# A change to a kernel

A Trainium2 kernel in raw Bass. Each change is traced through the code before it is run; then its result is given, and at the end why.

## The inputs

From the reference program:

~~~python
kernel_name = 'mk_flamingo_gated_d2_seqx_r8_1cd242'
~~~

The reference program's inputs, by name, type and shape:

~~~text
x: float32 [32, 128, 128]
ctx_1024: float32 [32, 77, 128]
g_xattn: float32 [2]
g_ffn: float32 [2]
L0_xattn_wq: float32 [128, 1024]
L0_xattn_wk: float32 [128, 1024]
L0_xattn_wv: float32 [128, 1024]
L0_xattn_wo: float32 [1024, 128]
L0_xattn_bo: float32 [128]
L0_xattn_w1: float32 [128, 512]
L0_xattn_b1: float32 [512]
L0_xattn_w2: float32 [512, 128]
L0_xattn_b2: float32 [128]
L0_xattn_ln1_g: float32 [128]
L0_xattn_ln1_b: float32 [128]
L0_xattn_ln2_g: float32 [128]
L0_xattn_ln2_b: float32 [128]
L0_ffn_gate_w: float32 [64, 128]
L0_ffn_gate_bias: float32 [64]
L0_ffn_Wg: float32 [64, 88, 128]
L0_ffn_Wu: float32 [64, 88, 128]
L0_ffn_Wd: float32 [64, 128, 88]
L0_ffn_Sg: float32 [176, 128]
L0_ffn_Su: float32 [176, 128]
L0_ffn_Sd: float32 [128, 176]
L1_xattn_Wq: float32 [32, 128]
L1_xattn_bq: float32 [32]
L1_xattn_Wk: float32 [32, 128]
L1_xattn_bk: float32 [32]
L1_xattn_Wv: float32 [128, 128]
L1_xattn_bv: float32 [128]
L1_ffn_scale: float32 [128]
L1_ffn_gate_w: float32 [16, 128]
L1_ffn_gate_b: float32 [16]
L1_ffn_mlp1_w: float32 [16, 256, 128]
L1_ffn_mlp1_b: float32 [16, 256]
L1_ffn_mlp2_w: float32 [16, 128, 128]
L1_ffn_mlp2_b: float32 [16, 128]
~~~

## The kernel

This version passes the check below. Parts that the changes do not touch are left out, as marked.

~~~python
import math
from contextlib import ExitStack
import numpy as np
import concourse.bass as bass
from concourse import mybir
F32 = mybir.dt.float32
BF16 = mybir.dt.bfloat16
I32 = mybir.dt.int32
U32 = mybir.dt.uint32
ALU = mybir.AluOpType
ACT = mybir.ActivationFunctionType
AX_X = mybir.AxisListType.X
P = 128
D = 128
B = 32
NC_CTX = 77
H, DH = 16, 64
INNER = H * DH
MLP = 512
E, NG, EI = 64, 8, 88
TOPK, TOPG = 8, 4
# ... lines 22 to 24 left out
CHUNKS = 2
TC = B // CHUNKS
G = 4
GC = TC // G
# ... lines 29 to 31 left out
BIG = 65536.0
# ... lines 33 to 36 left out
R_LN1G, R_LN1B, R_BO, R_B2, R_BV, R_GBIAS, R_GB1, R_END = 0, 128, 256, 384, 512, 640, 704, 720
C_ID, C_UP, C_LOW, C_STEP, C_SLOT, C_HOT, C_END = 0, 128, 256, 320, 336, 338, 338 + E1 * P
class Steps:
    def __init__(self, sem, eng):
        self.sem, self.eng, self.base, self.k = sem, eng, 0, 0
    def done(self, ins):
        ins.then_inc(self.sem, 1)
        self.k += 1
    def wait(self):
        self.eng.wait_ge(self.sem, self.base + self.k)
    def step(self, ins):
        self.done(ins)
        self.wait()
    def loop(self, lo, hi, body, per):
        start = self.base + self.k
        with self.eng.Fori(lo, hi) as i:
            self.base, self.k = (i - lo) * per + start, 0
            body(i)
            assert self.k == per, self.k
        self.base, self.k = start + (hi - lo) * per, 0
def build(nc, a):
    one = lambda i: bass.ds(i, 1)
    ctx = ExitStack()
    with ctx:
        def sb(name, shape, dt=F32):
            return ctx.enter_context(nc.sbuf_tensor("sb_" + name, shape, dt))
        def sem(name):
            return ctx.enter_context(nc.semaphore(name))
        X = sb("X", [P, B, D])
        Yf = sb("Y", [P, B * D])
        Y = Yf[:, :].rearrange("p (b d) -> p b d", b=B)
        XR = sb("XR", [P, TC, ROW])
        WGU = sb("WGU", [P, E, 2 * EI])
        RW_ = sb("RW", [P, E * D])
        WD = RW_[0:EI, :].rearrange("p (e d) -> p e d", e=E)
        CTX = RW_[0:NC_CTX, 0:B * D].rearrange("p (b d) -> p b d", b=B)
        WVT = RW_[0:DH, B * D:B * D + H * D].rearrange("p (h d) -> p h d", h=H)
        WO = RW_[0:DH, B * D + H * D:B * D + 2 * H * D].rearrange("p (h d) -> p h d", h=H)
        AW = sb("AW", [P, 4096])
        WQ, WK = AW[:, 0:1024], AW[:, 1024:2048]
        WH = AW[:, 2048:4096].rearrange("p (h d) -> p h d", h=H)
        A1 = sb("A1", [P, 7 * 1024])
        RT5 = sb("RT5", [P, 5 * 1024])
        W1 = sb("W1", [P, MLP])
        W2 = sb("W2", [P, MLP])
        VEC = sb("VEC", [P, V_END])
        ROWS = sb("ROWS", [P, R_END])
        CON = sb("CON", [P, C_HOT])
        TG = sb("TG", [P, 4])
        GWT = sb("GWT", [P, E])
        SGW = sb("SGW", [P, 4, EI])
        SDW = sb("SDW", [EI, 2, D])
        UPB = sb("UPB", [P, P], BF16)
        ONB = sb("ONB", [P, P], BF16)
        SELB = sb("SELB", [P, TC, E], BF16)
        CSB = sb("CSB", [P, TC, E], BF16)
        POS = sb("POS", [P, B * TOPK], U32)
        TE = sb("TE", [P, CHUNKS, 2], I32)
        TER = sb("TER", [1, CHUNKS * SLOTS], I32)
# ... lines 96 to 102 stand in the diff
        PS = ctx.enter_context(nc.psum_tensor("PS", [P, 8, 512], F32))
        ID = CON[:, C_ID:C_ID + P]
        SQQ, SQK, QN, KN, QT, PB, GB = (A1[:, 1024 * i:1024 * (i + 1)] for i in range(7))
        ZC, VN = RT5[0:NC_CTX, 1024:1024 + D], RT5[0:NC_CTX, 1152:1152 + D]
        QNT, KNT = RT5[:, 1280:1280 + D], RT5[:, 1408:1408 + NC_CTX]
# ... lines 108 to 113 left out
        RS, RC, RA, RB, RK = (RT5[:, 1024 * i:1024 * (i + 1)] for i in range(5))
# ... lines 115 to 128 left out
        CG = AW[0:NC_CTX, 0:512].rearrange("p (t n) -> p t n", t=G)
        CT = AW[:, 512:512 + G * NC_CTX]
        KP = AW[0:QK, 1024:1024 + G * NC_CTX]
        VP = AW[0:NC_CTX, 1536:2048].rearrange("p (t n) -> p t n", t=G)
        QP = AW[0:QK, 2048:2560]
        ZS = AW[0:NC_CTX, 2560:3072]
# ... lines 135 to 156 left out
        dstep, astep = sem("dve_step"), sem("act_step")
        gates, wh_mm, wh_ok = sem("gates"), sem("wh_mm"), sem("wh_ok")
        cbf = sem("const_bf16")
        a_z, a_vn, a_t, a_qk, a_q, a_k, a_sq, a_n2, a_rt, a_qn, a_kn = (sem("attn_" + n) for n in (
            "z", "vn", "zT", "zT_out", "q", "k", "squares", "sums", "roots", "qn", "kn"))
        a_qt, a_qte, a_p, a_pe, a_g, a_ge, a_o, a_y = (sem("attn_" + n) for n in (
            "qT", "qT_out", "p", "p_out", "g", "g_out", "o", "y"))
        m_z, m_t, m_te, m_h, m_he, m_o, m_x = (sem("mlp_" + n) for n in (
# ... lines 165 to 167 left out
        t_s, t_sel, t_rank, t_pos, t_te, t_ted, t_ter, t_rw = (sem("tab_" + n) for n in (
# ... lines 169 to 175 left out
        l_red, l_cg, l_fin, l_out = sem("l2_reduced"), sem("l2_ctx"), sem("l2_final"), sem("l2_stored")
# ... lines 177 to 181 left out
        n_x, n_z2, n_t2, n_t2e, n_g, n_d, n_de, n_r, n_rt, n_rte, n_acce, n_f = (sem("l2r_" + n) for n in (
            "x", "z", "zT", "zT_out", "gate", "diff", "silu", "weights", "wT", "wT_out", "sum_out", "sumT"))
        block = ctx.enter_context(nc.Block())
        def bank(n, k=1, p0=0, p1=P):
            return PS[p0:p1, n:n + k, :].rearrange("p a n -> p (a n)")
        gu_bank = [PS[:, 1 + 2 * u:3 + 2 * u, :].rearrange("p a (c n) -> p (a c) n", c=2) for u in range(2)]
        def chunk_tiles(c):
            return c * TC, (c + 1) * TC
# ... lines 190 to 196 left out
        def layer2_act(act):
            def attention(c):
                lo, hi = c * GC, (c + 1) * GC
                def projections(g):
                    act.wait_ge(n_t, g + 1)
                    nc.scalar.activation(XTL, bank(0), ACT.Copy).then_inc(n_te, 1)
                    act.wait_ge(n_ct, g + 1)
                    nc.scalar.activation(CT, bank(1)[:, 0:G * NC_CTX], ACT.Copy).then_inc(n_cte, 1)
# ... lines 205 to 215 left out
                with act.Fori(lo, hi - 1) as g:
# ... lines 217 to 219 left out
            def route(c):
                for i in range(GC):
                    act.wait_ge(n_t2, c * GC + i + 1)
# ... lines 223 to 227 left out
                for i in range(GC):
                    act.wait_ge(n_rt, c * GC + i + 1)
                    nc.scalar.activation(RTF[:, i * 512:(i + 1) * 512], bank(i, 1, 0, 48), ACT.Copy)
                    nc.scalar.activation(RTB[0:48, i * 512:(i + 1) * 512], bank(i, 1, 0, 48), ACT.Copy).then_inc(n_rte, 1)
            def experts(c):
                lo, hi = c * GC, (c + 1) * GC
                def sums(g):
                    act.wait_ge(l_y, g * E1 + (E1 + 2))
                    nc.scalar.activation(AT, PS[:, one(g % 2 + 4), :].rearrange("p a n -> p (a n)"),
                                         ACT.Copy).then_inc(n_acce, 1)
# ... lines 238 to 245 left out
                with act.Fori(lo + 1, hi) as g:
# ... lines 247 to 249 left out
            for c in range(CHUNKS):
                attention(c)
                route(c)
                experts(c)
        def layer2_dve(dve, S, bn, mean_rstd, second_norm, gathered):
            v = nc.vector
            mean, rstd, var, both, t1, t2 = (ST[:, i, :] for i in range(6))
# ... lines 257 to 263 stand in the diff
                        i = (g - lo) * G + t
                        ins = v.tensor_scalar(ZT[:, t * D:(t + 1) * D], X[:, g * G + t, :], mean[:, one(i)],
                                              rstd[:, one(i)], ALU.subtract, ALU.mult)
                    ins.then_inc(n_z, 1)
                def values(g):
                    dve.wait_ge(n_kv, g + 1)
                    v.tensor_tensor(VP, bank(4, 1, 0, NC_CTX).rearrange("p (t n) -> p t n", t=G),
                                    ROWS[0:NC_CTX, R_BV:R_BV + D].unsqueeze(1).to_broadcast([NC_CTX, G, D]),
                                    ALU.add).then_inc(n_vpe, 1)
                def sigmoid(g):
                    dve.wait_ge(n_se, g + 1)
                    v.tensor_scalar(ZS, ZS, 0.5, 0.5, ALU.mult, ALU.add).then_inc(n_sh, 1)
                def x(g):
                    dve.wait_ge(n_o, g + 1)
# ... lines 278 to 302 stand in the diff
                    for t in range(G):
                        i = (g - lo) * G + t
                        ins = v.tensor_scalar(t3(ZB, TC)[:, i, :], X[:, g * G + t, :], mean[:, one(i)],
                                              both[:, one(i)], ALU.subtract, ALU.mult)
                    ins.then_inc(n_z2, 1)
                S.step(v.tensor_scalar(t1, rstd, TG[:, 3:4], None, ALU.mult))
                S.step(v.tensor_tensor(t2, t1, mean, ALU.mult))
                S.done(v.tensor_scalar(t1, t1, 1.0, None, ALU.add))
                dve.wait_ge(n_z2, hi)
                S.wait()
                xc = X[:, c * TC:(c + 1) * TC, :]
                S.step(v.tensor_tensor(xc, xc, t1.unsqueeze(2).to_broadcast(sh), ALU.mult))
                S.done(v.tensor_tensor(xc, xc, t2.unsqueeze(2).to_broadcast(sh), ALU.subtract))
                dve.wait_ge(n_g, c + 1)
                S.step(v.tensor_tensor(GL[:, :, 0:E1], t3(bank(7)[:, 0:TC * E1], TC),
                                       ROWS[:, R_GB1:R_GB1 + E1].unsqueeze(1).to_broadcast([P, TC, E1]), ALU.add))
# ... lines 319 to 321 left out
                S.step(v.tensor_tensor(t3(GD, TC), GL[:, :, 0:E1], GM8[:, :, 0:1].to_broadcast([P, TC, E1]),
                                       ALU.subtract))
# ... lines 324 to 328 left out
                S.done(v.tensor_scalar(t3(GSEL, TC), GO[:, :, 0:E1], 2 * GONE, None, ALU.is_equal))
                dve.wait_ge(n_de, c + 1)
                S.step(v.reciprocal(GSB, GSB))
                S.step(v.tensor_tensor(GSA, GSA, GSB, ALU.mult))
                S.step(v.tensor_tensor(GSA, GSA, GSEL, ALU.mult))
                S.step(v.tensor_reduce(GSUM, t3(GSA, TC), AX_X, ALU.add))
                S.step(v.reciprocal(GSUM, GSUM))
                S.step(v.tensor_tensor(t3(GSA, TC), t3(GSA, TC), GSUM.unsqueeze(2).to_broadcast([P, TC, E1]), ALU.mult))
                S.step(v.tensor_copy(HIB, t3(GSA, TC)))
                S.step(v.tensor_copy(R48[:, :, 0, :], HIB))
                S.step(v.tensor_tensor(t3(GSA, TC), t3(GSA, TC), R48[:, :, 0, :], ALU.subtract))
                S.step(v.tensor_copy(HIB, t3(GSA, TC)))
                S.step(v.tensor_copy(R48[:, :, 1, :], HIB))
                v.tensor_tensor(R48[:, :, 2, :], t3(GSA, TC), R48[:, :, 1, :], ALU.subtract).then_inc(n_r, 1)
            def experts(c):
                lo, hi = c * GC, (c + 1) * GC
                def x(g):
                    dve.wait_ge(n_f, g + 1)
                    tiles = bass.ds(g * G, G)
                    v.scalar_tensor_tensor(X[:, tiles, :], t3(bank(7)), TG[:, 3:4], X[:, tiles, :], ALU.mult, ALU.add).then_inc(l_fin, 1)
                def group(g, first=False):
                    for e in range(E1 + 2):
# ... lines 351 to 358 left out
                            dve.wait_ge(l_bc, g * E1 + (k + 1))
                            dve.wait_ge(l_y, g * E1 + (k + 1))
                            v.scalar_tensor_tensor(SX[k % 2], SG[k % 2], (LIMIT + 1.0) / ALPHA, bank(2 + k % 2),
                                                   ALU.mult, ALU.mult).then_inc(l_sx, 1)
                        if e == 5 and not first:
# ... lines 364 to 371 stand in the diff
            dve.wait_ge(ld_hot, 16)
            v.tensor_copy(HOT, HOTF).then_inc(l_dve, 1)
            dve.wait_ge(ld_l, 16 * 7)
            dve.sem_inc(l_hm, 2)
            dve.sem_inc(l_sx, 2)
            for i in range(2):
                dve.wait_ge(e_st[i], 16 * (SS // 2) * CHUNKS)
            S.done(v.memset(RTB, 0.0))
            S.done(v.memset(GL[:, :, E1:E1 + 4], GONE))
            for c in range(CHUNKS):
# ... lines 382 to 384 left out
        def layer2_pe(pe):
            mm = nc.tensor.matmul
            def attention(c):
                lo, hi = c * GC, (c + 1) * GC
                def projections(g, first=False):
                    pe.wait_ge(n_z, g + 1)
                    for t in range(G):
                        ins = nc.tensor.transpose(PS[:, 0, t * P:(t + 1) * P], ZT[:, t * D:(t + 1) * D], ID)
                    ins.then_inc(n_t, 1)
                    pe.wait_ge(l_cg, g * 16 + 16)
                    for t in range(G):
                        ins = nc.tensor.transpose(PS[:, 1, t * NC_CTX:(t + 1) * NC_CTX], CG[:, t, :],
                                                  ID[0:NC_CTX, 0:NC_CTX])
# ... lines 398 to 401 left out
                    mm(bank(3, 1, 0, QK)[:, 0:G * NC_CTX], WKT, CT, start=True, stop=True)
                    if not first:
                        pe.wait_ge(n_vpe, g)
                    for t in range(G):
                        ins = mm(PS[0:NC_CTX, 4, t * D:(t + 1) * D], CT[:, t * NC_CTX:(t + 1) * NC_CTX], WVT1,
# ... lines 407 to 429 left out
            def route(c):
                for i in range(GC):
                    pe.wait_ge(n_z2, c * GC + i + 1)
# ... lines 433 to 435 left out
                for i in range(GC):
                    pe.wait_ge(n_t2e, c * GC + i + 1)
# ... lines 438 to 446 left out
            def experts(c):
# ... lines 448 to 477 left out
                with pe.Fori(lo + 1, hi) as g:
# ... lines 479 to 483 left out
            for c in range(CHUNKS):
# ... lines 485 to 488 left out
        def _(sp):
            for dst, name in ((CON, "con"), (VEC, "vec"), (ROWS, "rows")):
                sp.dma_start(dst[:], a[name]).then_inc(ld_c, 16)
            sp.dma_start(X[:, :, :], a["x"]).then_inc(ld_x, 16)
            sp.dma_start(CTX, a["ctx"]).then_inc(ld_x, 16)
# ... lines 494 to 503 left out
            for c in range(CHUNKS):
                z = ZERO.unsqueeze(1).to_broadcast([P, SLOTS, ROW])
                sp.dma_start(xs[c].rearrange("(s p) n -> p s n", p=P), z).then_inc(zeroed, 16)
            sp.dma_start(WGU[:, :, :], a["wgu"]).then_inc(ld_wgu, 16)
            for c in range(CHUNKS):
# ... lines 509 to 512 left out
            sp.wait_ge(a_y, B + 1)
            sp.dma_start(WD, a["wd"]).then_inc(ld_wd, 16)
            sp.wait_ge(t_rw, CHUNKS)
            for dst, name in ((W1E, "w1e"), (W2E, "w2e"), (WQT, "wqT1"), (WKT, "wkT1"), (WVT1, "wvT1"),
                              (GW1, "gw1"), (B2S, "b2s")):
# ... lines 518 to 524 stand in the diff
                    sp.wait_ge(p_sc[i], 16 * TOPK * (TC // 2) * (c + 1))
                def load(i, r):
                    sp.dma_start(XB[r][:, :, :], rows_of(xs[c], i)).then_inc(e_ld[r], 16)
                def store(i, r):
                    sp.wait_ge(e_ye, o + i + 1)
# ... lines 530 to 536 left out
                with sp.Fori(0, SS // 4 - 1) as q:
# ... lines 538 to 545 left out
            for c in range(CHUNKS):
                lo, hi = c * GC, (c + 1) * GC
                with sp.Fori(lo + 1, hi + 1 if hi < NGR else hi) as g:
                    sp.wait_ge(n_ct, g)
                    sp.dma_start(CG[:, :, :], a["ctx"][:, bass.ds(g * G, G), :]).then_inc(l_cg, 16)
                with sp.Fori(lo, hi) as g:
                    sp.wait_ge(l_fin, g + 1)
                    sp.dma_start(a["out"][:, bass.ds(g * G, G), :], X[:, bass.ds(g * G, G), :]).then_inc(l_out, 16)
            sp.wait_ge(l_out, 16 * NGR)
        @block.gpsimd
        def _(pool):
            def rows(c):
                if c:
                    for i in range(2):
                        pool.wait_ge(p_sc[i], 16 * TOPK * (TC // 2) * c)
                with pool.Fori(c * GC, (c + 1) * GC) as g:
                    pool.wait_ge(r_z, g + 1)
                    dst = XR[:, bass.ds(g * G - c * TC, G), 0:D]
                    nc.gpsimd.tensor_copy(dst, ZT[:, :].rearrange("p (t d) -> p t d", t=G)).then_inc(r_zc, 1)
            def scatter(c):
                pool.wait_ge(t_rw, c + 1)
                pool.wait_ge(r_zc, (c + 1) * GC)
                pool.wait_ge(zeroed, 16 * CHUNKS)
                lo, _ = chunk_tiles(c)
                for t in range(TC):
                    b = lo + t
                    for k in range(TOPK):
                        pool.indirect_dma_start(
                            out=xs[c], in_=XR[:, t, :], in_offset=None,
                            out_offset=bass.IndirectOffsetOnAxis(ap=POS[:, b * TOPK + k:b * TOPK + k + 1], axis=0),
                        ).then_inc(p_sc[t % 2], 16)
            def gather(c):
                lo, hi = chunk_tiles(c)
                for i in range(2):
                    pool.wait_ge(e_st[i], 16 * (SS // 2) * (c + 1))
                for b in range(lo, hi):
                    r = b % 4
                    if b >= 4:
                        pool.wait_ge(l_red, b - 3)
                    for k in range(TOPK):
                        pool.indirect_dma_start(
                            out=GBUF[r][:, k * D:(k + 1) * D], out_offset=None, in_=ys[c],
                            in_offset=bass.IndirectOffsetOnAxis(ap=POS[:, b * TOPK + k:b * TOPK + k + 1], axis=0),
                        ).then_inc(l_g[r], 16)
            for c in range(CHUNKS):
                rows(c)
                scatter(c)
            for c in range(CHUNKS):
                gather(c)
        @block.scalar
        def _(act):
# ... lines 597 to 599 left out
            for i in range(4):
                act.wait_ge(wh_mm, i + 1)
                nc.scalar.activation(AW[:, 2048 + 512 * i:2560 + 512 * i], bank(1 + i), ACT.Copy).then_inc(wh_ok, 1)
            def attention(c):
                lo, hi = chunk_tiles(c)
                def qk_in(b):
                    act.wait_ge(a_t, b + 1)
                    nc.scalar.activation(QNT, PS[:, 0, 0:P], ACT.Identity,
                                         bias=VEC[:, V_LN1B:V_LN1B + 1], scale=VEC[:, V_LN1G:V_LN1G + 1])
                    nc.scalar.activation(KNT, PS[:, 0, P:P + NC_CTX], ACT.Identity,
                                         bias=VEC[:, V_LN1B:V_LN1B + 1],
                                         scale=VEC[:, V_LN1G:V_LN1G + 1]).then_inc(a_qk, 1)
                def q_sq(b):
                    act.wait_ge(a_q, b + 1)
                    nc.scalar.activation(SQQ, bank(1, 2), ACT.Square).then_inc(a_sq, 1)
# ... lines 615 to 641 stand in the diff
                    act.wait_ge(m_t, g + 1)
                    nc.scalar.activation(XT, bank(0), ACT.Identity, bias=VEC[:, V_LN2B:V_LN2B + 1],
                                         scale=VEC[:, V_LN2G:V_LN2G + 1]).then_inc(m_te, 1)
                def gelu(g):
# ... lines 646 to 651 left out
                with act.Fori(lo, hi - 1) as g:
                    z_out(g + 1)
                    gelu(g + 1)
            def route(c):
                lo, hi = c * GC, (c + 1) * GC
                def z_out(g):
                    act.wait_ge(r_t, g + 1)
                    nc.scalar.activation(XT, bank(0), ACT.Copy).then_inc(r_te, 1)
# ... lines 660 to 665 left out
                with act.Fori(lo, hi - 1) as g:
                    z_out(g + 1)
                    silus(g + 1)
                act.wait_ge(r_le, (c + 1) * GC)
                nc.scalar.activation(RS, RS, ACT.Sigmoid).then_inc(t_s, 1)
            def experts(c):
                o = c * SS
                def x_out(i):
                    act.wait_ge(e_t, o + i + 1)
                    nc.scalar.activation(EXT, bank(0), ACT.Copy).then_inc(e_te, 1)
# ... lines 676 to 679 left out
                def y_out(i, u, first=False):
# ... lines 681 to 683 left out
                    nc.scalar.activation(YB[u][:, :, :].rearrange("p t n -> p (t n)"), bank(6 + u),
                                         ACT.Copy).then_inc(e_ye, 1)
                x_out(0)
                silu(0, 0)
                x_out(1)
# ... lines 689 to 696 stand in the diff
                with act.Fori(0, (SS - 8) // 4) as q:
                    for r in range(4):
                        body(q * 4 + (3 + r), 3 + r)
                i = 3 + (SS - 8)
                while i + 2 < SS:
                    body(i, i % 4)
# ... lines 703 to 707 left out
            for c in range(CHUNKS):
# ... lines 709 to 711 left out
            for c in range(CHUNKS):
# ... lines 713 to 715 left out
        def _(dve):
# ... lines 717 to 719 left out
            S.done(v.memset(N2[:], 1.0))
            S.done(v.memset(ONB[:], 1.0))
            S.done(v.memset(NT[:, 3, :], 1.0))
            dve.wait_ge(ld_c, 48)
            v.tensor_copy(UPB[:], CON[:, C_UP:C_UP + P]).then_inc(cbf, 1)
            dve.sem_inc(a_y, 1)
            dve.sem_inc(m_x, 1)
            dve.wait_ge(ld_x, 32)
            dve.wait_ge(gates, 1)
            def rsqrt(dst, src, tmp):
                S.step(v.tensor_scalar(tmp.bitcast(I32), src.bitcast(I32), 1, None, ALU.logical_shift_right))
                S.step(v.tensor_scalar(dst.bitcast(I32), tmp.bitcast(I32), -1, 0x5F3759DF, ALU.mult, ALU.add))
                for _ in range(3):
                    S.step(v.scalar_tensor_tensor(tmp, dst, -0.5, dst, ALU.mult, ALU.mult))
                    S.step(v.tensor_tensor(tmp, tmp, src, ALU.mult))
                    S.step(v.scalar_tensor_tensor(dst, tmp, 1.5, dst, ALU.add, ALU.mult))
            def mean_rstd(stats, mean, rstd, var, t1):
                f = lambda k: stats[:, :, k]
                S.step(v.tensor_tensor(mean, f(1), f(4), ALU.add))
                S.done(v.tensor_scalar(mean, mean, 0.5, None, ALU.mult))
                S.step(v.tensor_tensor(t1, f(1), f(4), ALU.subtract))
                S.done(v.tensor_tensor(var, f(2), f(5), ALU.add))
                S.step(v.scalar_tensor_tensor(t1, t1, 0.25, t1, ALU.mult, ALU.mult))
                S.step(v.scalar_tensor_tensor(var, var, 1.0 / D, t1, ALU.mult, ALU.add))
                S.step(v.tensor_scalar(var, var, EPS, None, ALU.add))
                rsqrt(rstd, var, t1)
            def second_norm(var, rstd, both, t1, t2):
                S.step(v.tensor_scalar(t2, var, -EPS, None, ALU.add))
                S.step(v.tensor_tensor(t2, t2, rstd, ALU.mult))
                S.step(v.tensor_tensor(t2, t2, rstd, ALU.mult))
# ... lines 750 to 827 stand in the diff
                        i = (g - lo) * G + t
                        ins = v.tensor_scalar(ZT[:, t * D:(t + 1) * D], Y[:, g * G + t, :], mean[:, one(i)],
                                              rstd[:, one(i)], ALU.subtract, ALU.mult)
                    ins.then_inc(m_z, 1)
                def x(g):
                    dve.wait_ge(m_o, g + 1)
                    tiles = bass.ds(g * G, G)
                    tmp = TMP.rearrange("p (t d) -> p t d", t=G)
                    S.step(v.tensor_tensor(tmp, bank(5).rearrange("p (t d) -> p t d", t=G), Y[:, tiles, :], ALU.add))
                    S.step(v.tensor_tensor(tmp, tmp, ROWS[:, R_B2:R_B2 + D].unsqueeze(1).to_broadcast([P, G, D]),
# ... lines 838 to 854 stand in the diff
                    for i in range(2):
# ... lines 856 to 862 stand in the diff
                        i = (g - lo) * G + t
                        ins = v.tensor_scalar(ZT[:, t * D:(t + 1) * D], X[:, g * G + t, :], mean[:, one(i)],
                                              rstd[:, one(i)], ALU.subtract, ALU.mult)
                    ins.then_inc(r_z, 1)
                def rest(g):
                    dve.wait_ge(r_l, g + 1)
                    v.tensor_copy(RS.rearrange("p (g n) -> p g n", g=GC)[:, g - lo, :], bank(7)[:, 0:G * E],
# ... lines 870 to 874 left out
                    v.scalar_tensor_tensor(X[:, bass.ds(g * G, G), :], bank(5).rearrange("p (t d) -> p t d", t=G),
                                           TG[:, 1:2], X[:, bass.ds(g * G, G), :], ALU.mult, ALU.add).then_inc(r_x, 1)
                z(lo)
                with dve.Fori(lo, hi - 1) as g:
# ... lines 879 to 885 left out
            def tables(c):
                t3 = lambda x, n=TC: x.rearrange("p (t e) -> p t e", t=n)
                C = t3(RC)
                dve.wait_ge(t_s, c + 1)
                S.step(v.tensor_tensor(C, t3(RS), ROWS[:, R_GBIAS:R_GBIAS + E].unsqueeze(1).to_broadcast([P, TC, E]),
                                       ALU.add))
                c8 = RC.rearrange("p (n w) -> p n w", w=8)
# ... lines 893 to 898 left out
                S.done(v.tensor_tensor(hi0, c8[:, :, 0:4], c8[:, :, 4:8], ALU.max))
                S.step(v.tensor_tensor(lo0, c8[:, :, 0:4], c8[:, :, 4:8], ALU.min))
                S.done(v.tensor_tensor(hi1, hi0[:, :, 0:2], hi0[:, :, 2:4], ALU.max))
                S.done(v.tensor_tensor(m1, hi0[:, :, 0:2], hi0[:, :, 2:4], ALU.min))
# ... lines 903 to 910 left out
                sh = [P, TC, NG, NG]
# ... lines 912 to 932 left out
                S.done(v.memset(CSB[:, 0, :], 0.0))
                sel3 = t3(RB)
                for t in range(1, TC):
                    S.wait()
                    S.done(v.tensor_tensor(CSB[:, t, :], CSB[:, t - 1, :], sel3[:, t - 1, :], ALU.add))
                S.wait()
                v.memset(NT[:, 2, 0:1], 0.0).then_inc(t_sel, 1)
                S.step(v.tensor_tensor(RS, RS, RB, ALU.mult))
                sm = RK[:, 512:512 + TC]
                S.step(v.tensor_reduce(sm, t3(RS), AX_X, ALU.add))
                S.step(v.tensor_scalar(sm, sm, 1e-20, None, ALU.add))
                S.step(v.reciprocal(sm, sm))
                S.step(v.tensor_scalar(sm, sm, 2.5, None, ALU.mult))
                S.done(v.tensor_tensor(XR[:, :, D:ROW], t3(RS), sm.unsqueeze(2).to_broadcast([P, TC, E]), ALU.mult))
                dve.wait_ge(t_rank, c + 1)
                nt, end, base = NT[:, 0, :], NT[:, 1, :], NT[:, 2, :]
                S.step(v.tensor_copy(end, bank(7)[:, 0:E]))
                sh = [P, E, TC]
                big = RC.rearrange("p (e j) -> p e j", e=E)
                S.step(v.tensor_tensor(big, end.unsqueeze(2).to_broadcast(sh),
                                       CON[:, C_STEP:C_STEP + TC].unsqueeze(1).to_broadcast(sh), ALU.is_gt))
                S.step(v.tensor_reduce(nt, big, AX_X, ALU.add))
                S.step(v.tensor_tensor_scan(end, NT[:, 3, :], nt, 0.0, ALU.mult, ALU.add))
                S.step(v.tensor_tensor(base, end, nt, ALU.subtract))
                S.step(v.tensor_scalar(base, base, float(P), None, ALU.mult))
                n = SLOTS // 2
                for j in range(2):
                    w = RC[0:n, 64 * j:64 * j + 64]
                    S.done(v.tensor_scalar(w, end[0:n], CON[0:n, C_SLOT + j:C_SLOT + j + 1], None, ALU.is_le))
                S.wait()
                S.step(v.tensor_reduce(NT[0:n, 0, 0:2], RC[0:n, 0:128].rearrange("p (j e) -> p j e", j=2), AX_X, ALU.add))
                v.tensor_scalar(TE[0:n, c, :], NT[0:n, 0, 0:2], E - 1.0, None, ALU.min).then_inc(t_te, 1)
                S.step(v.tensor_tensor(t3(RA), bank(5, 2).rearrange("p (t e) -> p t e", t=TC),
                                       base.unsqueeze(1).to_broadcast([P, TC, E]), ALU.add))
                S.step(v.tensor_scalar(RA, RA, -1.0, BIG, ALU.mult, ALU.add))
                S.step(v.tensor_tensor(RA, RA, RB, ALU.mult))
# ... lines 969 to 980 stand in the diff
                    e = slot_experts(dve, c, i)
                    dve.wait_ge(e_si, o + i + 1)
                    dve.wait_ge(e_ht, o + i + 1)
                    for t in range(G):
                        ins = v.scalar_tensor_tensor(EH[:, t, :], ESI[:, t, :], XB[r][:, t, one(e[t] + D)],
# ... lines 986 to 991 left out
                def body(i, r):
                    hT_out(i, r)
                    h(i + 1, (r + 1) % 4)
                done = 0
                if c:
                    done = GC * 8
                    start = (c - 1) * TC
                    def steps8(q):
# ... lines 1000 to 1013 stand in the diff
                route(c)
            dve.sem_inc(e_h, 1)
            dve.wait_ge(t_ter, 16 * CHUNKS)
            for c in range(CHUNKS):
                experts(c)
            layer2_dve(dve, S, bn, mean_rstd, second_norm, gathered)
        @block.tensor
        def _(pe):
# ... lines 1022 to 1030 left out
            def attention(c):
                lo, hi = chunk_tiles(c)
                def T(b):
                    pe.wait_ge(a_z, b + 1)
                    nc.tensor.transpose(PS[:, 0, 0:P], ZT[:, 0:D], ID)
                    nc.tensor.transpose(PS[:, 0, P:P + NC_CTX], ZC, ID[0:NC_CTX, 0:NC_CTX]).then_inc(a_t, 1)
# ... lines 1037 to 1041 left out
                def k(b):
                    for j in range(2):
                        ins = mm(PS[0:NC_CTX, 3 + j, :], KNT, WK[:, 512 * j:512 * (j + 1)], start=True, stop=True)
                    ins.then_inc(a_k, 1)
                def qT(b):
                    pe.wait_ge(a_qn, b + 1)
                    for j in range(8):
                        ins = nc.tensor.transpose(bank(5, 2)[:, j * P:(j + 1) * P], QN[:, j * P:(j + 1) * P], ID)
                    ins.then_inc(a_qt, 1)
                def p(b):
                    pe.wait_ge(a_qte, b + 1)
                    pe.wait_ge(a_kn, b + 1)
                    pe.wait_ge(a_vn, b + 1)
                    for j in range(2):
                        ins = mm(PS[:, 5 + j, :], VN, KN[0:NC_CTX, 512 * j:512 * (j + 1)], start=True, stop=True)
                    ins.then_inc(a_p, 1)
                def g(b):
                    pe.wait_ge(a_pe, b + 1)
                    for h in range(H):
# ... lines 1061 to 1071 stand in the diff
                T(lo)
                q(lo)
                k(lo)
                with pe.Fori(lo, hi - 1) as b:
                    T(b + 1)
# ... lines 1077 to 1086 left out
            def transposes(ready, done, g):
                pe.wait_ge(ready, g + 1)
                for t in range(G):
                    ins = nc.tensor.transpose(PS[:, 0, t * P:(t + 1) * P], ZT[:, t * D:(t + 1) * D], ID)
                ins.then_inc(done, 1)
            def mlp(c):
                lo, hi = c * GC, (c + 1) * GC
# ... lines 1094 to 1097 left out
                def down(g):
                    pe.wait_ge(m_x, g + 1)
# ... lines 1100 to 1107 left out
                with pe.Fori(lo, hi - 1) as g:
# ... lines 1109 to 1144 left out
            def experts(c):
                o = c * SS
                def T(i, r):
                    pe.wait_ge(e_ld[r], i * 4 + (4 * o + 16 - 4 * r))
                    for t in range(G):
                        ins = nc.tensor.transpose(PS[:, 0, t * P:(t + 1) * P], XB[r][:, t, 0:D], ID)
                    ins.then_inc(e_t, 1)
# ... lines 1152 to 1172 left out
                T(0, 0)
                gu(0, 0)
                T(1, 1)
                gu(1, 1)
                hT(0)
# ... lines 1178 to 1186 stand in the diff
                    for r in range(4):
                        body(q * 4 + (3 + r), (3 + r) % 4)
                i = 3 + (SS - 8)
                while i + 2 < SS:
                    body(i, i % 4)
# ... lines 1192 to 1198 left out
            for c in range(CHUNKS):
# ... lines 1200 to 1208 left out
            pe.wait_ge(t_ter, 16 * CHUNKS)
# ... lines 1210 to 1212 left out
            for c in range(CHUNKS):
# ... lines 1214 to 1277 left out
~~~

## The check

Each version is built for the chip and then run in the instruction-level simulator with its race detector on. The run must end, and the outputs must be finite and agree with the reference within bounds. A version can fail by a data race, a semaphore race, a deadlock, NaN or inf, wrong values, a read of memory that it has not written, or a refusal by the build. The simulator fills memory that was never written with NaN and refuses most reads of bytes that still belong to an earlier tile.

## Change 1, to the kernel above

~~~diff
--- before.py
+++ after.py
@@ -96,7 +96,10 @@
         ZT = sb("ZT", [P, G * D])
         BS = sb("BS", [P, TC, 6])
         BSC = sb("BSC", [P, TC, 6])
-        ST = sb("ST", [P, 12, TC])
+        ST = sb("ST", [P, 6, TC])
+        BSX = sb("BSX", [P, TC, 6])
+        STX = sb("STX", [P, 3, TC])
+        STC = sb("STC", [NC_CTX, 3, TC])
         N2 = sb("N2", [P, 2 * H])
         RN = sb("RN", [P, 2 * H])
         NT = sb("NT", [P, 4, E])
@@ -257,7 +260,6 @@
             sh = [P, TC, D]
             def attention(c):
                 lo, hi = c * GC, (c + 1) * GC
-                bn(X, BS, c * TC, TC)
                 mean_rstd(BS, mean, rstd, var, t1)
                 def z(g):
                     for t in range(G):
@@ -278,25 +280,27 @@
                     tiles = bass.ds(g * G, G)
                     v.scalar_tensor_tensor(X[:, tiles, :], t3(bank(6)), TG[:, 2:3], X[:, tiles, :], ALU.mult,
                                            ALU.add).then_inc(n_x, 1)
+                    dve.wait_ge(n_x, g + 1)
+                    bn(X, BS, ([(g - lo) * G + t for t in range(G)], [g * G + t for t in range(G)]))
                 z(lo)
                 values(lo)
                 dve.wait_ge(n_t, lo + 1)
                 z(lo + 1)
-                with dve.Fori(lo, hi - 2) as g:
+                def body(g):
                     sigmoid(g)
                     dve.wait_ge(n_t, g + 2)
                     z(g + 2)
                     x(g)
                     values(g + 1)
+                S.loop(lo, hi - 2, body, 1)
                 sigmoid(hi - 2)
                 x(hi - 2)
                 values(hi - 1)
                 sigmoid(hi - 1)
                 x(hi - 1)
-                dve.wait_ge(n_x, hi)
+                S.wait()
             def route(c):
                 lo, hi = c * GC, (c + 1) * GC
-                bn(X, BS, c * TC, TC)
                 mean_rstd(BS, mean, rstd, var, t1)
                 second_norm(var, rstd, both, t1, t2)
                 with dve.Fori(lo, hi) as g:
@@ -364,8 +368,8 @@
                             x(g - 1)
                         if c + 1 < CHUNKS and e >= 6 and e % 3 == 0 and e < 18:
                             r = e // 3 - 2
-                            gathered(g * 4 + ((c + 1 - c) * TC + r), r)
-                gathers = G if c + 1 < CHUNKS else 0
+                            gathered(g * 4 + (TC + r), r, (c + 1) * TC)
+                gathers = 2 * G if c + 1 < CHUNKS else 0
                 group(lo, True)
                 S.loop(lo + 1, hi, group, gathers)
                 x(hi - 1)
@@ -518,7 +522,7 @@
                 sp.dma_start(dst, a[name]).then_inc(ld_l, 16)
             sp.dma_start(HOTF, a["hot"]).then_inc(ld_hot, 16)
             def rows_of(t, step):
-                return t[bass.ds(step * (G * P), G * P), :].rearrange("(t p) n -> p t n", p=P)
+                return t[bass.ds(step * (G * P), G * P), :].rearrange("(p t) n -> p t n", p=P)
             for c in range(CHUNKS):
                 o = c * SS
                 for i in range(2):
@@ -615,27 +619,35 @@
                 def k_sq(b):
                     act.wait_ge(a_k, b + 1)
                     nc.scalar.activation(SQK[0:NC_CTX, :], bank(3, 2, 0, NC_CTX), ACT.Square).then_inc(a_sq, 1)
-                def roots(b):
-                    act.wait_ge(a_n2, b + 1)
-                    nc.scalar.activation(RN[:], N2[:], ACT.Sqrt).then_inc(a_rt, 1)
+                def roots(b, j):
+                    act.wait_ge(a_n2, b * 2 + (1 + j))
+                    h = slice(j * H, (j + 1) * H)
+                    nc.scalar.activation(RN[:, h], N2[:, h], ACT.Sqrt).then_inc(a_rt, 1)
                 def out2(ready, done, dst, b):
                     act.wait_ge(ready, b + 1)
                     nc.scalar.activation(dst, bank(5, 2), ACT.Copy).then_inc(done, 1)
+                def g_out(b, j):
+                    act.wait_ge(a_g, b * 2 + (1 + j))
+                    nc.scalar.activation(GB[:, 512 * j:512 * (j + 1)], bank(5 + j), ACT.Copy).then_inc(a_ge, 1)
                 qk_in(lo)
                 q_sq(lo)
+                roots(lo, 0)
                 k_sq(lo)
-                roots(lo)
+                roots(lo, 1)
                 with act.Fori(lo, hi - 1) as b:
                     qk_in(b + 1)
                     out2(a_qt, a_qte, QT, b)
                     q_sq(b + 1)
                     out2(a_p, a_pe, PB, b)
+                    roots(b + 1, 0)
                     k_sq(b + 1)
-                    roots(b + 1)
-                    out2(a_g, a_ge, GB, b)
+                    g_out(b, 0)
+                    roots(b + 1, 1)
+                    g_out(b, 1)
                 out2(a_qt, a_qte, QT, hi - 1)
                 out2(a_p, a_pe, PB, hi - 1)
-                out2(a_g, a_ge, GB, hi - 1)
+                g_out(hi - 1, 0)
+                g_out(hi - 1, 1)
             def mlp(c):
                 lo, hi = c * GC, (c + 1) * GC
                 def z_out(g):
@@ -689,8 +701,8 @@
                 silu(1, 1)
                 x_out(2)
                 def body(i, r, first=False):
+                    x_out(i + 2)
                     silu(i + 1, (r + 1) % 2)
-                    x_out(i + 2)
                     y_out(i - 1, (r - 1) % 2, first)
                 body(1, 1, c == 0)
                 body(2, 2, c == 0)
@@ -750,78 +762,89 @@
                 S.step(v.tensor_scalar(t2, t2, EPS, None, ALU.add))
                 rsqrt(both, t2, t1)
                 S.step(v.tensor_tensor(both, both, rstd, ALU.mult))
-            def bn(src, dst, lo, n):
-                with dve.Fori(0, n) as i:
-                    v.bn_stats(dst[:, i, :], src[:, i + lo, :])
-                S.done(v.memset(NT[:, 2, 0:1], 0.0))
+            def bn(src, dst, places):
+                v.memset(NT[:, 2, 0:1], 0.0)
+                for i, j in zip(*places):
+                    ins = v.bn_stats(dst[:, i, :], src[:, j, :])
+                S.done(ins)
+            mean, rstd, var, both, t1, t2 = (ST[:, i, :] for i in range(6))
+            k = slice(0, NC_CTX)
+            def attention_stats(c):
+                lo, _ = chunk_tiles(c)
+                def four(q):
+                    for j in range(G):
+                        v.bn_stats(BSX[:, q * G + j, :], X[:, q * G + (lo + j), :])
+                        ins = v.bn_stats(BSC[k, q * G + j, :], CTX[:, q * G + (lo + j), :])
+                    S.done(ins)
+                S.loop(0, TC // G, four, 1)
                 S.wait()
-            mean, rstd, var, both, meanc, rstdc, t1, t2, varc = (ST[:, i, :] for i in range(9))
+                mean_rstd(BSX, STX[:, 0, :], STX[:, 1, :], var, t1)
+                second_norm(var, STX[:, 1, :], STX[:, 2, :], t1, t2)
+                mean_rstd(BSC[k], STC[:, 0, :], STC[:, 1, :], STC[:, 2, :], t1[k])
             def attention(c):
                 lo, hi = chunk_tiles(c)
-                bn(X, BS, lo, TC)
-                with dve.Fori(0, TC) as i:
-                    v.bn_stats(BSC[0:NC_CTX, i, :], CTX[:, i + lo, :])
-                S.step(v.memset(NT[:, 2, 0:1], 0.0))
-                mean_rstd(BS, mean, rstd, var, t1)
-                second_norm(var, rstd, both, t1, t2)
-                k = slice(0, NC_CTX)
-                mean_rstd(BSC[k], meanc[k], rstdc[k], varc[k], t1[k])
-                xc, yc = X[:, lo:hi, :], Y[:, lo:hi, :]
-                sh = [P, TC, D]
-                S.step(v.tensor_tensor(yc, xc, mean.unsqueeze(2).to_broadcast(sh), ALU.subtract))
-                S.step(v.tensor_tensor(yc, yc, rstd.unsqueeze(2).to_broadcast(sh), ALU.mult))
-                S.step(v.tensor_tensor(yc, yc, ROWS[:, R_BO:R_BO + D].unsqueeze(1).to_broadcast(sh), ALU.add))
+                meanx, rstdx, bothx = (STX[:, i, :] for i in range(3))
+                meanc, rstdc = (STC[:, i, :] for i in range(2))
                 def z(b):
                     i = b - lo
-                    v.tensor_scalar(ZT[:, 0:D], X[:, b, :], mean[:, one(i)], both[:, one(i)], ALU.subtract, ALU.mult)
-                    v.tensor_scalar(ZC, CTX[:, b, :], meanc[k, one(i)], rstdc[k, one(i)],
+                    v.tensor_scalar(ZT[:, 0:D], X[:, b, :], meanx[:, one(i)], bothx[:, one(i)], ALU.subtract, ALU.mult)
+                    v.tensor_scalar(ZC, CTX[:, b, :], meanc[:, one(i)], rstdc[:, one(i)],
                                     ALU.subtract, ALU.mult).then_inc(a_z, 1)
-                def norms(b):
-                    dve.wait_ge(a_sq, b * 2 + 1)
-                    v.tensor_reduce(N2[:, 0:H], SQQ.rearrange("p (h d) -> p h d", h=H), AX_X, ALU.add)
-                    dve.wait_ge(a_sq, b * 2 + 2)
-                    v.tensor_reduce(N2[k, H:2 * H], SQK[k, :].rearrange("p (h d) -> p h d", h=H),
-                                    AX_X, ALU.add).then_inc(a_n2, 1)
-                    dve.wait_ge(a_rt, b + 1)
-                    S.step(v.tensor_scalar(RN[:], RN[:], 1e-12, None, ALU.max))
-                    S.step(v.reciprocal(RN[:], RN[:]))
-                    v.tensor_tensor(QN.rearrange("p (h d) -> p h d", h=H),
-                                    bank(1, 2).rearrange("p (h d) -> p h d", h=H),
-                                    RN[:, 0:H].unsqueeze(2).to_broadcast([P, H, DH]), ALU.mult).then_inc(a_qn, 1)
-                    v.tensor_tensor(KN[k, :].rearrange("p (h d) -> p h d", h=H),
-                                    bank(3, 2, 0, NC_CTX).rearrange("p (h d) -> p h d", h=H),
-                                    RN[k, H:2 * H].unsqueeze(2).to_broadcast([NC_CTX, H, DH]),
-                                    ALU.mult).then_inc(a_kn, 1)
+                def next_z(b):
+                    dve.wait_ge(a_t, b)
+                    z(b)
+                def residual(b):
+                    i = b - lo
+                    S.step(v.tensor_scalar(Y[:, b, :], X[:, b, :], meanx[:, one(i)], rstdx[:, one(i)],
+                                           ALU.subtract, ALU.mult))
+                    S.done(v.tensor_tensor(Y[:, b, :], Y[:, b, :], ROWS[:, R_BO:R_BO + D], ALU.add))
+                def vn(b):
+                    i = b - lo
+                    S.step(v.tensor_scalar(VN, CTX[:, b, :], meanc[:, one(i)], rstdc[:, one(i)],
+                                           ALU.subtract, ALU.mult))
+                    S.step(v.tensor_tensor(VN, VN, ROWS[k, R_LN1G:R_LN1G + D], ALU.mult))
+                    v.tensor_tensor(VN, VN, ROWS[k, R_LN1B:R_LN1B + D], ALU.add).then_inc(a_vn, 1)
+                def normalise(b, j, n, squares, src, dst, done):
+                    h = slice(j * H, (j + 1) * H)
+                    dve.wait_ge(a_sq, b * 2 + (1 + j))
+                    v.tensor_reduce(N2[0:n, h], squares.rearrange("p (h d) -> p h d", h=H), AX_X,
+                                    ALU.add).then_inc(a_n2, 1)
+                    dve.wait_ge(a_rt, b * 2 + (1 + j))
+                    S.step(v.tensor_scalar(RN[0:n, h], RN[0:n, h], 1e-12, None, ALU.max))
+                    S.step(v.reciprocal(RN[0:n, h], RN[0:n, h]))
+                    v.tensor_tensor(dst.rearrange("p (h d) -> p h d", h=H), src.rearrange("p (h d) -> p h d", h=H),
+                                    RN[0:n, h].unsqueeze(2).to_broadcast([n, H, DH]), ALU.mult).then_inc(done, 1)
+                def queries(b):
+                    normalise(b, 0, P, SQQ, bank(1, 2), QN, a_qn)
+                def keys(b):
+                    normalise(b, 1, NC_CTX, SQK[k, :], bank(3, 2, 0, NC_CTX), KN[k, :], a_kn)
                 def y(b):
                     dve.wait_ge(a_o, b + 1)
                     v.tensor_tensor(Y[:, b, :], bank(7)[:, 0:D], Y[:, b, :], ALU.add).then_inc(a_y, 1)
-                def vn(b):
-                    S.step(v.tensor_tensor(VN, ZC, ROWS[k, R_LN1G:R_LN1G + D], ALU.mult))
-                    v.tensor_tensor(VN, VN, ROWS[k, R_LN1B:R_LN1B + D], ALU.add).then_inc(a_vn, 1)
-                def next_z(b):
-                    dve.wait_ge(a_t, b)
-                    z(b)
+                    dve.wait_ge(a_y, b + 2)
+                    bn(Y, BS, ([b - lo], [b]))
                 z(lo)
-                dve.wait_ge(a_z, lo + 1)
                 vn(lo)
-                norms(lo)
+                queries(lo)
+                keys(lo)
                 next_z(lo + 1)
-                def body(b):
-                    norms(b + 1)
+                def body(b, last=False):
+                    if not last:
+                        next_z(b + 2)
+                    residual(b)
+                    queries(b + 1)
                     dve.wait_ge(a_p, b + 1)
                     vn(b + 1)
-                    next_z(b + 2)
+                    keys(b + 1)
                     y(b)
-                S.loop(lo, hi - 2, body, 3)
-                norms(hi - 1)
-                dve.wait_ge(a_p, hi - 1)
-                vn(hi - 1)
-                y(hi - 2)
+                S.loop(lo, hi - 2, body, 9)
+                body(hi - 2, True)
+                residual(hi - 1)
+                S.wait()
                 y(hi - 1)
-                dve.wait_ge(a_y, hi + 1)
+                S.wait()
             def mlp(c):
                 lo, hi = c * GC, (c + 1) * GC
-                bn(Y, BS, c * TC, TC)
                 mean_rstd(BS, mean, rstd, var, t1)
                 def z(g):
                     for t in range(G):
@@ -838,17 +861,21 @@
                                            ALU.add))
                     v.scalar_tensor_tensor(X[:, tiles, :], tmp, TG[:, 0:1], X[:, tiles, :], ALU.mult,
                                            ALU.add).then_inc(m_x, 1)
+                    dve.wait_ge(m_x, g + 2)
+                    bn(X, BS, ([(g - lo) * G + t for t in range(G)], [g * G + t for t in range(G)]))
                 z(lo)
                 dve.wait_ge(m_t, lo + 1)
                 z(lo + 1)
+                if c + 1 < CHUNKS:
+                    attention_stats(c + 1)
                 def body(g):
                     dve.wait_ge(m_t, g + 2)
                     z(g + 2)
                     x(g)
-                S.loop(lo, hi - 2, body, 2)
+                S.loop(lo, hi - 2, body, 3)
                 x(hi - 2)
                 x(hi - 1)
-                dve.wait_ge(m_x, hi + 1)
+                S.wait()
             def route(c):
                 lo, hi = c * GC, (c + 1) * GC
                 if c:
@@ -856,7 +883,6 @@
                         dve.wait_ge(p_sc[i], 16 * TOPK * (TC // 2) * c)
                 else:
                     dve.wait_ge(zeroed, 16 * CHUNKS)
-                bn(X, BS, c * TC, TC)
                 mean_rstd(BS, mean, rstd, var, t1)
                 def z(g):
                     for t in range(G):
@@ -969,12 +995,21 @@
                 for t in range(TC):
                     ins = v.max(m8[:, t, :], t3(RA)[:, t, :])
                 S.step(ins)
-                v.tensor_scalar(POS[:, c * TC * TOPK:(c + 1) * TC * TOPK], RK[:, 0:TC * 8], -1.0, BIG,
-                                ALU.mult, ALU.add).then_inc(t_rw, 1)
-            def gathered(b, r):
+                pos = POS[:, c * TC * TOPK:(c + 1) * TC * TOPK]
+                slot, r4 = (RC[:, 128 * i:128 * (i + 1)].bitcast(U32) for i in range(2))
+                S.step(v.tensor_scalar(pos, RK[:, 0:TC * 8], -1.0, BIG, ALU.mult, ALU.add))
+                S.done(v.tensor_scalar(slot, pos, 7, G - 1, ALU.logical_shift_right, ALU.bitwise_and))
+                S.step(v.tensor_scalar(r4, pos, P - 1, 2, ALU.bitwise_and, ALU.logical_shift_left))
+                S.step(v.tensor_tensor(slot, slot, r4, ALU.bitwise_or))
+                S.step(v.tensor_scalar(pos, pos, 9, 9, ALU.logical_shift_right, ALU.logical_shift_left))
+                v.tensor_tensor(pos, pos, slot, ALU.bitwise_or).then_inc(t_rw, 1)
+                dve.wait_ge(t_rw, c + 1)
+            def gathered(b, r, lo):
                 dve.wait_ge(l_g[r], (b - r) * (4 * TOPK) + 16 * TOPK)
                 S.step(v.tensor_reduce(RED, GBUF[r].rearrange("p (k d) -> p d k", k=TOPK), AX_X, ALU.add))
                 v.scalar_tensor_tensor(X[:, b, :], RED, TG[:, 1:2], X[:, b, :], ALU.mult, ALU.add).then_inc(l_red, 1)
+                dve.wait_ge(l_red, b + 1)
+                bn(X, BS, ([b - lo], [b]))
             def experts(c):
                 o = c * SS
                 def h(i, r):
@@ -1000,14 +1035,15 @@
                         for r in range(8):
                             body(q * 8 + r, r % 4)
                             if r % 2:
-                                gathered(q * 4 + (start + r // 2), r // 2)
-                    S.loop(0, GC, steps8, 4)
+                                gathered(q * 4 + (start + r // 2), r // 2, start)
+                    S.loop(0, GC, steps8, 8)
                 with dve.Fori(done // 4, SS // 4 - 1) as q:
                     for r in range(4):
                         body(q * 4 + r, r)
                 for i in range(SS - 4, SS - 1):
                     body(i, i % 4)
                 hT_out(SS - 1, 3)
+            attention_stats(0)
             for c in range(CHUNKS):
                 attention(c)
                 mlp(c)
@@ -1061,11 +1097,13 @@
                         r = DH * (h % 2)
                         ins = mm(PS[r:r + DH, 5 + h // 8, (h // 2 % 4) * D:(h // 2 % 4 + 1) * D],
                                  PB[:, h * DH:(h + 1) * DH], WH[:, h, :], start=True, stop=True)
-                    ins.then_inc(a_g, 1)
+                        if h % 8 == 7:
+                            ins.then_inc(a_g, 1)
                 def o(b):
-                    pe.wait_ge(a_ge, b + 1)
                     pe.wait_ge(a_y, b + 1)
                     for j in range(8):
+                        if j % 4 == 0:
+                            pe.wait_ge(a_ge, b * 2 + (1 + j // 4))
                         ins = mm(PS[:, 7, 0:D], QT[:, j * P:(j + 1) * P], GB[:, j * D:(j + 1) * D],
                                  start=(j == 0), stop=(j == 7))
                     ins.then_inc(a_o, 1)
@@ -1178,9 +1216,9 @@
                 T(2, 2)
                 def body(i, r):
                     gu(i + 1, (r + 1) % 4)
+                    T(i + 2, (r + 2) % 4)
                     hT(i)
                     down(i - 1, (r - 1) % 2)
-                    T(i + 2, (r + 2) % 4)
                 body(1, 1)
                 body(2, 2)
                 with pe.Fori(0, (SS - 8) // 4) as q:
~~~

### Trace

1. The hunks, in order.
   - ST goes from 12 rows to 6. BSX, STX and STC are new.
   - Layer-2 attention drops the bulk `bn(X, BS, ...)`, puts one inside `x(g)`, and uses `S.loop(..., 1)`.
   - Layer-2 experts: `gathered` takes a base and `gathers = 2 * G`.
   - `rows_of` becomes "(p t)".
   - ACT attention: roots and g_out are split in halves (a_n2, a_rt, a_g, a_ge count by 2).
   - ACT experts: x_out moves before silu.
   - DVE: new `bn`, `attention_stats`, rewritten attention. mlp x gains bn with per 3, and route drops bn.
   - tables: POS is permuted through RC. gathered gains bn with per 8.
   - PE: a_g in halves, a_ge waited inside `o`, and T before hT/down.

2. Space. Net growth is BSX 384 + STX 192 + STC 192 - 384 = 384 B. Printed tensors in bytes: X and Y 32768, XR 12288 (ROW 192), WGU 45056, RW 32768, AW 16384, A1 28672, RT5 20480, W1 and W2 4096, ROWS 2880, CON 1352, small weights 2704, UPB and ONB 512, SELB and CSB 4096, POS 1024, TE 16, TER about 1536 (if SLOTS is 192), ZT 2048, BS and BSC 768, ST 384, N2 and RN 256, NT 1024, new ones 768. That is 211880, against about 212,800. VEC must fit in about 900 B; V_END is left out. A column of constants of that kind would be small, so nothing printed overflows.

3. Step counts. Attention body: residual 2, queries 2, vn 2, keys 2, bn 1 = 9, matching `S.loop(lo, hi - 2, body, 9)`. mlp x: two steps and bn = 3. Layer-1 steps8: four gathered of 2 = 8. Layer-2 group: e = 6, 9, 12, 15 give four gathered, 8 = 2*G. Layer-2 attention: 1. All agree with the assertion.

4. Are statistics read before they land? mlp: `x(hi - 1)` ends in bn, then `S.wait()` precedes route's mean_rstd. Attention ends `y(hi - 1)`, `S.wait()`. Each bn waits for its source: y(0) brings a_y to 2 (one from sem_inc) and waits b+2 = 2; y(31) waits 33. m_x likewise has a head start of 1 and waits g+2. n_x starts at 0 and waits g+1. l_red waits b+1. These counts cannot be met early.

5. The last gathered bn of layer-2 chunk 1 (g=3, b = 12+16+3 = 31, BS index 15) has no S.wait after it. The SX operations at e=16 and 17 follow on strict-FIFO DVE and increment l_sx. They feed the down products, l_y and n_f, and `x(hi - 1)` waits n_f. Attention(1) is therefore ordered after that bn. For chunk 0 the h operations after the last gathered feed e_h to PE and return through later waits. Closed.

6. Does removing the bulk bn lose a WAR wait on mean? Route's mean_rstd follows an S.wait covering all z. mlp's follows attention's final S.wait. Layer-2 route likewise. Between `attention_stats(1)` and mlp(0), mean and rstd are left alone; only var, t1 and t2 are scratch. STX is overwritten only after attention(0) has ended. BSC and CTX reads precede a_y 33, after which SP loads WD over CTX.

7. Attention, b=0 to 1. DVE: z(0), vn(0), queries(0) waits a_sq 1, sets a_n2 1, waits a_rt 1. ACT: q_sq, roots(0,0) waits a_n2 1, k_sq, roots(0,1) waits 2. In the loop ACT runs qk_in(1), QT, q_sq(1), PB(0), roots(1,0) waiting 3, k_sq(1), g_out(0,0) waiting a_g 1, roots(1,1) waiting 4, g_out(0,1) waiting a_g 2. DVE keys(1) provides 4 before y(0) waits a_o. No cycle appears. At b=30 `body(hi - 2, True)` skips z(32)-style overrun, since lo+2 would pass hi. The PE loop body is left out past T(b+1); ACT's order implies qT, q, p, k, g, o.

8. Buffer hazards. QN(1) is written after q_sq(1), which follows the QT copy of qT(0). KN and VN(1) come after a_p 1. SQQ is refilled after roots saw the reduction. N2 halves are refilled after a_rt. RN is rewritten after a_n2, which follows the QN product in FIFO order. roots(b,1) reads all 128 partitions of N2, and 77..127 hold the memset 1.0. The new residual write to Y[:, b] is finished by the S.step in queries before y(b), and by the explicit S.wait at hi-1.

9. Banks. g: heads 0..7 write bank 5 and h=7 increments; heads 8..15 write bank 6. ACT reads bank 5 while PE writes bank 6, which are different banks. The Trainium skill states matmuls complete in program order, so the increment at h=7 covers heads 0..6. `o` waits a_ge 2b+1 for GB columns 0..511 and 2b+2 before j=4. DVE keys reads banks 3 and 4 beside g_out on 5 and 6.

10. POS. For old row 512q+128t+p, slot = t, r4 = 4p, high part 512q. The result is 512q+4p+t, which "(p t)" loads to partition p, tile t, so slot experts still match. Load and gather agree if store uses rows_of as well. `S.done(slot)` then `S.step(r4)` covers both before the in-place OR; pos is overwritten after both reads. RC 0..255 aliases ZC and VN, and `dve.wait_ge(t_rw, c + 1)` stands before attention(1) writes them. Earlier RC readers ended in S.step. Both ALU stages are bitwise on U32, with 128 columns on each side.

11. Experts order. PE T(i+2) overwrites bank 0 after gu(i+1), which needs EXT of i+1 and so the copied bank 0. ACT x_out(i+2) waits for T(i+2), which follows gu(i+1)'s reads of EXT. A four-slot XB needs at most the store of i-2, whose down ran in body(i-1). The SP order is left out, but no cycle follows from the printed lines.

12. bn's memset of NT[:, 2, 0:1] touches base, which tables has finished with. The riskiest accesses are the ZC writes over the slot table, closed by the t_rw wait, and the BS read after the last gathered, closed by the n_f chain. Remaining doubt sits in the space margin and left-out loops. The forecast is a pass.

Verdict before the run: it passes the check (chance of passing: 84 in 100).

### Result

The version passed the check.

## Why change 1 passed

A near version failed with a data race:

~~~text
RaceCondition: Single-core race (core 0)
WRITE(sb_RT5) without proper synchronization with prior op READ(sb_RT5) which is DVE instruction #688, but this WRITE is only synchronized with DVE instructions through #687.
Prior Instruction I-4132 : DVE TensorTensor wait:S[dve_step]>=369 out=[dt.uint32@sb_POS_set:[[256, 128], [1, 128]]] in=[dt.uint32@sb_POS_set:[[256, 128], [1, 128]], dt.uint32@sb_RT5_set+1024:[[5120, 128], [1, 128]]] op=AluOpType.bitwise_or  update:S[tab_rows]++1
[cut]
~~~

From that version to this one:

~~~diff
--- before.py
+++ after.py
@@ -1004,4 +1004,5 @@
                 S.step(v.tensor_scalar(pos, pos, 9, 9, ALU.logical_shift_right, ALU.logical_shift_left))
                 v.tensor_tensor(pos, pos, slot, ALU.bitwise_or).then_inc(t_rw, 1)
+                dve.wait_ge(t_rw, c + 1)
             def gathered(b, r, lo):
                 dve.wait_ge(l_g[r], (b - r) * (4 * TOPK) + 16 * TOPK)
~~~

The riskiest place is the handover from `tables(0)` to `attention(1)`. The change puts slot scratch in `RC`, `RT5[:, 1024:2048]`; `slot` takes its first 128 columns. `ZC` is `RT5[0:NC_CTX, 1024:1024 + D]`, the same columns on 77 partitions. The last reader is `v.tensor_tensor(pos, pos, slot, ALU.bitwise_or).then_inc(t_rw, 1)`, which raises `t_rw`, not `dve_step`.

The same change moved the statistics into `attention_stats`, called inside `mlp(c)` for the next chunk. `attention(1)` now opens with `z(lo)`, whose second instruction writes `ZC`. The added `dve.wait_ge(t_rw, c + 1)` orders that write after the read.

The near version lacks only that wait. Its message names I-4132, the `bitwise_or` reading `sb_RT5_set+1024` and updating `tab_rows`, as unsynchronized with a later write to `sb_RT5`. `POS` without an offset points to chunk 0; the writer is cut, and is likely the `ZC` write.

In the original kernel the final POS operation read `RK`, and `attention` began with `bn` and many waited steps before `ZC` was written. The rule comes from the message and from the DVE wait that cured it: even a same-engine overwrite on DVE needs a wait or an explicit drain covering the earlier reader. The Trainium skill measures only a read after a write without a wait; this order on a chip was not run.

The trace in hindsight. Step 10 decided it: it found that "RC 0..255 aliases ZC and VN" and named the `t_rw` wait as standing before `attention(1)` writes them. It did not mention that moving the statistics removed the waits that used to open `attention`.

Step 7 has a false reason: "since lo+2 would pass hi". The skipped call at b = 30 is `next_z(32)`, and hi - 2 + 2 equals hi; lo + 2 is 18.

Step 2 assumed SLOTS for the TER size and left V_END open, because left-out lines define both. Steps 5, 7, 10 and 11 leaned on left-out lines for the `l_sx` indices, the PE loop order, the store's use of `rows_of` and the SP order. The pass settles these for the build and simulator.

To carry over. When scratch is placed in columns that another phase reuses, and the waited work opening that phase is moved away, check that a wait or an explicit drain covering the last reader stands before the first overwrite, even on the same engine.
